# A change to a kernel

A Trainium2 kernel in raw Bass. Each change is traced through the code before it is run; then its result is given, and at the end why.

## The inputs

From the reference program:

~~~python
kernel_name = 'mk_adj_resnorm_d1_adj_r2_350559'
_drawn_inputs = setup_inputs
def setup_inputs(seed: int=0):
    np.random.seed(seed)
    _w = jnp.asarray
    def _rec_inputs():
        import jax
        import jax.numpy as jnp
        _gk = jax.random.key(seed)
        x = -0.006082 + 1.001 * jax.random.normal(jax.random.fold_in(_gk, 1), (32, 256, 64), jnp.float32)
        _a = jax.random.bernoulli(jax.random.fold_in(_gk, 2), 0.0078125, (32, 256, 256))
        _a = jnp.logical_or(_a, jnp.swapaxes(_a, -1, -2))
        _a = jnp.logical_or(_a, jnp.eye(256, dtype=bool))
        _af = _a.astype(jnp.float32)
        _af = _af * jax.random.uniform(jax.random.fold_in(_gk, 3), (32, 256, 256), jnp.float32, 0.05, 4.42607)
        adj = _af
        return (x, adj)
    x, adj = _rec_inputs()
    def _L0_gnn_setup():
        import jax, jax.numpy as jnp
        import numpy as np
        key = jax.random.key(seed)
        ks = jax.random.split(key, 6)
        B, N, F, H, O = (2, 256, 64, 192, 64)
        x = jax.random.normal(ks[0], (B, N, F), dtype=jnp.float32)
        adj = jax.random.normal(ks[1], (B, N, N), dtype=jnp.float32)
        W1 = jax.random.normal(ks[2], (2 * F, H), dtype=jnp.float32) * (1.0 / np.sqrt(2 * F))
        b1 = jax.random.normal(ks[3], (H,), dtype=jnp.float32) * 0.02
        W2 = jax.random.normal(ks[4], (H, O), dtype=jnp.float32) * (1.0 / np.sqrt(H))
        b2 = jax.random.normal(ks[5], (O,), dtype=jnp.float32) * 0.02
        return {'x': x, 'adj': adj, 'W1': W1, 'b1': b1, 'W2': W2, 'b2': b2}
    _L0_gnn_all = _L0_gnn_setup()
    _L0_gnn_in = {k: v for k, v in _L0_gnn_all.items() if k in ('W1', 'b1', 'W2', 'b2')}
    del _L0_gnn_all
    return {'x': x, 'adj': adj, 'L0_gnn_W1': _L0_gnn_in['W1'], 'L0_gnn_b1': _L0_gnn_in['b1'], 'L0_gnn_W2': _L0_gnn_in['W2'], 'L0_gnn_b2': _L0_gnn_in['b2']}
def setup_inputs(seed=0):
    import zlib
    import numpy as np
    out = dict(_drawn_inputs(seed))
    spreads = {}
    factors = {'L0_gnn_b1': 3.735}
    for name, (base, spread) in spreads.items():
        noise = np.random.default_rng([zlib.crc32(name.encode()), seed]).standard_normal(out[name].shape)
        drawn = base * np.exp(spread * noise) if base else spread * noise
        out[name] = jnp.asarray(drawn.astype(out[name].dtype))
    for name, factor in factors.items():
        out[name] = (out[name] * factor).astype(out[name].dtype)
    return out
~~~

## The kernel

This version passes the check below. Parts that the changes do not touch are left out, as marked.

~~~python
from contextlib import ExitStack
from itertools import groupby
import numpy as np
import concourse.bass as bass
from concourse import mybir
ALU = mybir.AluOpType
ACT = mybir.ActivationFunctionType
F32 = mybir.dt.float32
BF16 = mybir.dt.bfloat16
F16 = mybir.dt.float16
I32 = mybir.dt.int32
AX = mybir.AxisListType
GRAPHS, N, F, H, O = 32, 256, 64, 192, 64
EPS = 1e-5
P = 128
NT = N // P
PAIRS = GRAPHS // 2
HT = H - P
TILES = 2 * NT
# ... lines 20 to 25 left out
SMALL, NSMALL = 10, 7
CAPS = [128, 128, 128, 116, 96, 68, 48, 28, 28] + [SMALL] * NSMALL
BIG_SLOTS = len(CAPS) - NSMALL
# ... lines 29 to 43 left out
def segments_of(tile, index):
    if tile == "tail" and index == 0:
# ... lines 46 to 48 left out
    for b in [index] if tile == "main" else REGIONS[index]:
        for cap, slots in groupby(BLOCKS[b], key=lambda s: CAPS[s]):
            slots = list(slots)
            out.append((groups, base, WIDTH[b], place(slots[0])[1], len(slots), cap))
        base += groups * WIDTH[b]
    return out
UNITS = [(tile, index, segments_of(tile, index)) for tile, index in (
# ... lines 56 to 62 stand in the diff
    return BLOCKS[block][-1] + 1
def adds_of(unit):
    return sum(1 if cap == SMALL else n for *_, n, cap in UNITS[unit][2])
# ... lines 66 to 68 left out
ADDS = {tile: sum(adds_of(i) for i in range(NU) if UNITS[i][0] == tile) for tile in ("main", "tail")}
NHOT = BIG_SLOTS + 1
GENERAL_STEPS = 7
CONSTS = {}
def constants():
    p = np.arange(P)[:, None]
    node = np.arange(TILES * P)[None, :] % P
    arrays = dict(
# ... lines 77 to 82 left out
        row=(np.float16, dict(
            tie_row=(P - 1 - node) / P,
            neg_given=np.array([[-slots_given(r) for r in range(P)] * TILES]))),
# ... lines 86 to 89 left out
        general=(np.float32, dict(
            marks=np.broadcast_to(MARK + np.arange(N)[None, :], (P, N)),
            iota=np.broadcast_to(np.arange(N)[None, :], (P, N)))),
# ... lines 93 to 95 left out
        at = 0
# ... lines 97 to 101 left out
WEIGHTS = dict(w1a=(0, 2 * H), w1b=(2 * H, 2 * H), b1m=(4 * H, 1), b1t=(4 * H + 1, 1), w2m=(4 * H + 2, O),
# ... lines 103 to 106 left out
        both = np.zeros((2, P // 2, 2, a.shape[1]), np.float32)
# ... lines 108 to 117 left out
    def __init__(self, i, offset, general=False):
# ... lines 119 to 121 left out
        self.side = offset % 2
        self.data = 2 * i + offset
        self.general = general
        self.i, self.offset = i, offset
    def follows(self, k):
        return not isinstance(self.n, int) or self.n >= k
    def at(self, distance):
        return Pair(self.i, self.offset + distance, self.general)
def build(nc, x, xT, adj, weights, half, row, single, general_consts, out):
# ... lines 131 to 133 left out
    with ExitStack() as ctx:
        def sb(name, shape, dt=F32):
            return ctx.enter_context(nc.sbuf_tensor(name, shape, dt))
        def bank(name):
            return ctx.enter_context(nc.psum_tensor(name, [P, 512], F32))
        def sem(name):
            return ctx.enter_context(nc.semaphore(name))
        def both(name, shape, dt=F32):
            return [sb(f"{name}{s}", shape, dt) for s in range(2)]
# ... lines 143 to 149 left out
        tie_row, neg_given = row_pad[:, 0:TILES * P], row_pad[:, TILES * P:2 * TILES * P]
        before, small_marks = const("before"), const("small_marks")
        ident = sb("ident", [P, P], BF16)
        ones = sb("ones", [P, 512], BF16)
# ... lines 154 to 180 left out
        x_sb = both("x_sb", [P, TILES, F])
        xT_sb = both("xT_sb", [P, N])
        mask = both("mask", [P, TILES, N], BF16)
        deg = both("deg", [P, TILES])
        deg16 = both("deg16", [P, TILES], BF16)
        neg_key = sb("neg_key", [P, TILES])
        rank = sb("rank", [P, TILES])
        junk2 = sb("junk2", [P, TILES, P], BF16)
# ... lines 189 to 195 stand in the diff
        over_sum = sb("over_sum", [1, 1])
        over_int = sb("over_int", [1, 1], I32)
        xb = both("xb", [P, TILES, F])
        db = both("db", [P, TILES, F])
# ... lines 200 to 211 left out
        small_sum, small_sum_t = sb("small_sum", [P, TILES, SMALL]), sb("small_sum_t", [P, NT, SMALL])
# ... lines 213 to 217 left out
        rstd = sb("rstd", [P, TILES])
        centred = sb("centred", [P, TILES, O])
# ... lines 220 to 226 stand in the diff
        rows_cleared = sem("rows_cleared")
        weights_loaded = sem("weights_loaded")
# ... lines 229 to 239 left out
        deg16_ready, neg_keys_ready = sem("deg16_ready"), sem("neg_keys_ready")
        keys_ready = sem("keys_ready")
        ranks_ready = sem("ranks_ready")
        perm_ready = sem("perm_ready")
        maskT_ready = sem("maskT_ready")
        maskT_copied = sem("maskT_copied")
        slots_ready = sem("slots_ready")
        slots_copied = sem("slots_copied")
        excess_ready = sem("excess_ready")
        over_ready = sem("over_ready")
# ... lines 250 to 254 left out
        u_ready, u_copied = sem("u_ready"), sem("u_copied")
        v_ready, vh_ready = sem("v_ready"), sem("vh_ready")
        vl_ready = sem("vl_ready")
        sums_started = sem("sums_started")
        hot_ready = sem("hot_ready")
        seeded = sem("seeded")
# ... lines 261 to 263 left out
        permT_ready, permT_copied = sem("permT_ready"), sem("permT_copied")
        y_ready, y_copied = sem("y_ready"), sem("y_copied")
        z_ready, z_added = sem("z_ready"), sem("z_added")
# ... lines 267 to 283 left out
        def general_loop(eng, body, after=None):
# ... lines 285 to 311 left out
            def body(pair, first=False):
                load_adj(pair)
                load_xT(pair.at(-1))
                load_x(pair)
                if not first:
                    store(pair.at(-5))
# ... lines 318 to 448 left out
        def _(eng):
            eng.wait_ge(weights_ready, 1)
            eng.activation(idle_act[:, :], ones32[:, 0:1], ACT.Sqrt)
            def copy_degrees(pair):
                eng.wait_ge(degrees_ready, TILES * (pair.n + 1))
                if pair.follows(2):
                    eng.wait_ge(excess_ready, pair.n - 1)
                eng.copy(deg16[pair.side][:, :], deg[pair.side][:, :]).then_inc(deg16_ready, 1)
            def ranks(pair):
                eng.wait_ge(keys_ready, pair.n + 1)
                eng.wait_ge(neg_keys_ready, pair.n + 1)
                if pair.follows(1):
                    eng.wait_ge(perm_ready, pair.n)
                for c in range(TILES):
                    last = eng.activation(junk2[:, c, :], bx0[:, c * P:c * P + P], ACT.Sign,
                                          bias=neg_key[:, c:c + 1], accum_out=rank[:, c:c + 1])
                last.then_inc(ranks_ready, 1)
            def high_x(pair):
                eng.wait_ge(x_loaded[pair.side], 16 * (pair.half + 1))
                if pair.follows(1):
                    eng.wait_ge(xs_ready, pair.n)
                eng.copy(xh[:, :, :], x_sb[pair.side][:, :, :]).then_inc(xh_ready, 1)
            def middle_x(pair):
                eng.wait_ge(xr_ready, pair.n + 1)
                eng.copy(xm[:, :, :], xr[:, :, :]).then_inc(xm_ready, 1)
            def copy_maskT(pair):
                for g, b in enumerate((bx1, bx2)):
                    eng.wait_ge(maskT_ready, 2 * pair.n + g + 1)
                    if pair.follows(1):
                        eng.wait_ge(slots_ready, 2 * (pair.n - 1) + g + 1)
# ... lines 479 to 494 stand in the diff
                    eng.wait_ge(u_ready, 2 * pair.n)
                eng.copy(xs[:, :], bx2[:, 0:N]).then_inc(xs_copied, 1)
            def copy_u(pair):
                if not pair.general and pair.follows(2):
                    eng.wait_ge(sums_started, 3 * (pair.n - 1))
                eng.wait_ge(u_ready, 2 * pair.n + 1)
                eng.activation(um[pair.side][:, :, :].rearrange("p c r -> p (c r)"), bx0[:, :], ACT.Identity,
                               bias=b1ms[:, 0:1]).then_inc(u_copied, 1)
                eng.wait_ge(u_ready, 2 * pair.n + 2)
                eng.activation(ut[pair.side][:, :, :].rearrange("p t r -> p (t r)"), bx1[:, 0:N], ACT.Identity,
                               bias=b1ts[:, 0:1]).then_inc(u_copied, 1)
            def high_v(pair, g):
                eng.wait_ge(v_ready, 2 * pair.n + g + 1)
                if not pair.general and pair.follows(2):
                    eng.wait_ge(gathered, NU * (pair.n - 1))
                b = (bx1, bx2)[g]
                eng.copy(vh[pair.side][:, g * NT:g * NT + NT, :].rearrange("p t h -> p (t h)"),
                         b[:, 0:NT * H]).then_inc(vh_ready, 1)
            def copy_permT(pair):
                eng.wait_ge(permT_ready, pair.n + 1)
# ... lines 515 to 521 stand in the diff
                    eng.wait_ge(z_ready, pair.n)
                eng.copy(y_sb[:, :, :].rearrange("p t o -> p (t o)"), by[:, 0:TILES * O]).then_inc(y_copied, 1)
            def seed(pair, unit):
                tile, _, segments = UNITS[unit]
                eng.wait_ge(u_copied, 2 * (pair.n + 1))
                if unit >= BANKS:
                    released(pair, unit - BANKS)
                elif pair.follows(1):
                    released(pair.at(-1), max(u for u in range(NU) if u % BANKS == unit))
                else:
                    eng.wait_ge(banks_set, BANKS)
                for segment in segments:
                    groups, _, _, _, slots, cap = segment
# ... lines 535 to 537 left out
                    eng.copy(view(segment, ring[unit % BANKS]), u).then_inc(seeded, 1)
# ... lines 539 to 544 left out
            def deviation(pair):
                eng.wait_ge(moments_ready, TILES * (pair.n + 1))
                if pair.follows(1):
                    eng.wait_ge(rstd_ready, pair.n)
                eng.activation(std[:, :], moments[:, :, 1:2].rearrange("p c one -> p (c one)"), ACT.Sqrt,
                               bias=const("eps")).then_inc(std_ready, 1)
            def body(pair, order=True, prepare=True, turn=True, finish=True, settle=True):
                new, old, second = pair.at(1), pair.at(-1), pair.at(2)
# ... lines 553 to 602 stand in the diff
            eng.wait_ge(consts_loaded["half"], 16)
# ... lines 604 to 622 stand in the diff
                body(Pair(i, 0))
                body(Pair(i, 1))
            body(Pair(0, PAIRS - 2), order=False)
            body(Pair(0, PAIRS - 1), order=False, prepare=False)
            body(Pair(0, PAIRS), order=False, prepare=False, turn=False)
            body(Pair(0, PAIRS + 1), order=False, prepare=False, turn=False, finish=False)
            def general(pair):
                body(pair.at(-2), prepare=False, turn=False, finish=False, settle=False)
# ... lines 631 to 636 left out
        def _(eng):
# ... lines 638 to 642 left out
            def turn_x_max():
                eng.wait_ge(scale_step, X_CHUNKS + 2)
                eng.matmul(ring[1][0:1, 0:P], x_max1[:, :], const("ident32"), start=True, stop=True).then_inc(x_turned, 1)
            def spread_x_top():
                eng.wait_ge(scale_step, X_CHUNKS + 4)
                eng.matmul(ring[2][:, 0:1], ones32[0:1, :], x_top[:, :], start=True, stop=True).then_inc(x_top_spread, 1)
            def set_banks():
                eng.wait_ge(scale_step, X_CHUNKS + 5)
                for b in ring:
                    eng.matmul(b[:, :], ones[:, 0:P], ones[:, :], start=True, stop=True).then_inc(banks_set, 1)
# ... lines 653 to 659 stand in the diff
                                      ident[:, :], start=False, stop=(c == TILES - 1), skip_group_check=True)
                last.then_inc(keys_ready, 1)
            def turn_masks(pair):
                eng.wait_ge(perm_ready, pair.n + 1)
                if pair.follows(1):
                    eng.wait_ge(vl_ready, 2 * pair.n)
                for g, b in enumerate((bx1, bx2)):
                    for k in range(NT):
                        for t in range(NT):
                            at = k * N + t * P
                            last = eng.matmul(b[:, at:at + P], mask[pair.side][:, g * NT + t, k * P:k * P + P],
# ... lines 671 to 686 stand in the diff
                    eng.matmul(b[:, N:2 * N], ones[:, 0:P], maskT[:, g * NT, :], start=True, stop=False)
                    eng.matmul(b[:, N:2 * N], before[:, :], maskT[:, g * NT + 1, :], start=False,
                               stop=True).then_inc(slots_ready, 1)
            def sort_x(pair):
                eng.wait_ge(xl_ready, pair.n + 1)
                eng.wait_ge(maskT_copied, 2 * pair.n + 2)
                parts = (xh, xm, xl)
                for t in range(NT):
                    for s, part in enumerate(parts):
                        for g in range(2):
                            last = eng.matmul(bx2[g * F:g * F + F, t * P:t * P + P], part[:, g * NT + t, :],
# ... lines 698 to 704 stand in the diff
                eng.wait_ge(slots_copied, 2 * pair.n + 1)
                for g in range(2):
                    last = eng.matmul(bx0[:, g * N:g * N + N], w1ab[:, g * P:g * P + P], xs[:, :], start=True,
                                      stop=True)
                last.then_inc(u_ready, 1)
                eng.wait_ge(slots_copied, 2 * pair.n + 2)
                eng.matmul(bx1[:, 0:N], w1ab[:, 2 * P:2 * H], xs[:, :], start=True, stop=True).then_inc(u_ready, 1)
            def hidden_v(pair):
                if not pair.follows(1):
                    eng.wait_ge(weights_ready, 10)
                eng.wait_ge(xT_loaded[pair.side], 16 * (pair.half + 1))
                eng.wait_ge(u_copied, 2 * (pair.n + 1))
                for t in range(NT):
                    for g, b in enumerate((bx1, bx2)):
                        rows = slice(g * F, g * F + F)
                        last = eng.matmul(b[:, t * H:t * H + H], xT_sb[pair.side][rows, t * P:t * P + P],
                                          w1n[rows, :], start=True, stop=True)
# ... lines 722 to 735 stand in the diff
                    for tile in ("main", "tail"):
                        eng.wait_ge(added[tile], ADDS[tile] * (pair.n + 1))
                if pair.follows(1):
                    eng.wait_ge(z_added, pair.n)
                for t in range(NT):
                    to = by[:, t * 2 * O:(t + 1) * 2 * O]
                    for g in range(2):
                        eng.matmul(to[:, g * O:g * O + O], sm[pair.side][:, g * NT + t, :], w2ms[:, :],
                                   start=(g == 0), stop=False, skip_group_check=True)
                    last = eng.matmul(to, st[pair.side][:, t, :], w2ts[:, :, :].rearrange("p g o -> p (g o)"),
                                      start=False, stop=True, skip_group_check=True)
                last.then_inc(y_ready, 1)
            def unsort_y(pair):
                eng.wait_ge(y_copied, pair.n + 1)
                eng.wait_ge(permT_copied, pair.n + 1)
                for g in range(2):
                    for t in range(NT):
                        at = TILES * O + (g * NT + t) * O
                        last = eng.matmul(by[:, at:at + O], permT[pair.side][:, g * NT + t, :],
                                          y_sb[:, t * 2 + g, :], start=True, stop=True)
                last.then_inc(z_ready, 1)
            def gather_into(side, b, tile, selection, n, seeds=True):
                steps = [(k, part) for k in range(NT) for part in (vh, vl)]
                if tile == "main":
                    for g in range(2):
                        for s, (k, part) in enumerate(steps):
                            last = eng.matmul(b[:, g * n:g * n + n], part[side][:, g * NT + k, 0:P],
                                              selection(g * NT + k), start=(s == 0 and not seeds),
                                              stop=(s == len(steps) - 1), skip_group_check=True)
                else:
                    for s, (k, part) in enumerate(steps):
                        for g in range(2):
                            last = eng.matmul(b[g * HT:g * HT + HT, 0:n], part[side][:, g * NT + k, P:H],
# ... lines 769 to 771 left out
            def gather(pair, unit):
# ... lines 773 to 775 left out
                eng.wait_ge(hot_ready, NHOT * pair.n + min(last_slot(unit), NHOT))
                eng.wait_ge(seeded, NSEED * pair.n + SEEDS_BEFORE[unit + 1])
                b = ring[unit % BANKS]
                region, at = region_of(index) if tile == "main" else (index, 0)
                n = NT * WIDTH[index] if tile == "main" else REGION_COLS[index]
                def selection(c):
# ... lines 782 to 856 stand in the diff
        def _(eng):
            eng.memset(over_sum[:, :], 0.0).then_inc(over_added, 1)
            eng.memset(ones32[:, :], 1.0).then_inc(weights_ready, 1)
            eng.memset(ones[:, :], 1.0).then_inc(consts_ready, 1)
# ... lines 861 to 867 stand in the diff
                                      ALU.add, accum_out=deg[pair.side][:, c:c + 1]).then_inc(degrees_ready, 1)
            def permutation(pair):
                eng.wait_ge(ranks_ready, pair.n + 1)
                if pair.follows(2):
                    eng.wait_ge(permT_ready, pair.n - 1)
                for c in range(TILES):
                    last = eng.tensor_scalar(perm[pair.side][:, c, :], signs, rank[:, c:c + 1], None,
                                             ALU.is_equal)
                last.then_inc(perm_ready, 1)
            def low_v(pair, g):
                eng.wait_ge(vh_ready, 2 * pair.n + g + 1)
                if not pair.general and pair.follows(2):
                    eng.wait_ge(gathered, NU * (pair.n - 1))
                c = slice(g * NT, g * NT + NT)
                eng.scalar_tensor_tensor(out=vl[pair.side][:, c, :].rearrange("p t h -> p (t h)"),
                                         in0=(bx1, bx2)[g][:, 0:NT * H], scalar=1.0,
                                         in1=vh[pair.side][:, c, :].rearrange("p t h -> p (t h)"),
                                         op0=ALU.mult, op1=ALU.subtract).then_inc(vl_ready, 1)
# ... lines 886 to 894 left out
            def scale_weights(next_one):
# ... lines 896 to 919 left out
                eng.tensor_scalar(w1ab[:, :], w1s[:, :], up, None, ALU.mult).then_inc(weights_ready, 1)
                eng.tensor_scalar(b1ms[:, :], b1m, up, None, ALU.mult).then_inc(weights_ready, 1)
                eng.tensor_scalar(b1ts[:, :], b1t, up, None, ALU.mult).then_inc(weights_ready, 1)
                for g in range(2):
                    rows = slice(g * F, g * F + F)
                    for to, at, n in ((0, g * P, P), (P, 2 * P + g * HT, HT)):
                        eng.tensor_scalar(w1n[rows, to:to + n], w1b[rows, at:at + n], up[rows, :], -1.0, ALU.mult,
                                          ALU.mult).then_inc(weights_ready, 1)
                eng.tensor_scalar(w2ms[:, :], w2m, down[:, 0:1], None, ALU.mult).then_inc(weights_ready, 1)
                eng.tensor_scalar(w2ts[:, :, :], w2t, down[:, 0:1], None, ALU.mult).then_inc(weights_ready, 1)
            def start_sums(pair):
                eng.wait_ge(u_copied, 2 * (pair.n + 1))
                eng.wait_ge(excess_ready, pair.n + 1)
                if not pair.general:
                    eng.wait_ge(over_ready, pair.n + 1)
# ... lines 935 to 937 left out
                if pair.general:
                    eng.memset(sm[side][:, :, :], 0.0).then_inc(sums_started, 2)
                    eng.memset(st[side][:, :, :], 0.0).then_inc(sums_started, 1)
# ... lines 941 to 952 stand in the diff
                    eng.wait_ge(slots_copied, 2 * (pair.n + 1))
                    if pair.follows(2):
                        eng.wait_ge(gathered, NU * (pair.n - 1))
                side = pair.side
                for s in range(first, last):
                    block, off = place(s)
                    region, at = region_of(block)
# ... lines 960 to 975 stand in the diff
                            small_marks[:, :].rearrange("p (s r) -> p s r", r=SMALL).unsqueeze(1)
                            .broadcast_to([P, TILES * NT, NSMALL, SMALL]),
                            ALU.is_equal).then_inc(hot_ready, 1)
            def add(pair, unit, segment=0, part=0):
# ... lines 980 to 982 left out
                if unit < 2:
                    eng.wait_ge(sums_started, 3 * (pair.n + 1))
                done = ADDS_BEFORE[unit] + sum(n for *_, n, _ in segments[:segment]) + part
                v = view(segments[segment], ring[unit % BANKS])
                to = first_ranks((sm if tile == "main" else st)[pair.side], segments[segment])
# ... lines 988 to 990 left out
                eng.scalar_tensor_tensor(out=to, in0=v, scalar=0.0, in1=to, op0=ALU.max,
                                         op1=ALU.add).then_inc(added[tile], 1)
            def small_views(pair, unit):
# ... lines 994 to 996 left out
                to = (sm if main else st)[pair.side][:, :, 0:SMALL]
                return view(segments[-1], ring[unit % BANKS]), of[:, :, :, :], part[:, :, :], to, 0 if main else 1
            def clamp_small(pair, unit):
                v, of, _, _, k = small_views(pair, unit)
                eng.wait_ge(gathered, NU * pair.n + unit + 1)
                if pair.follows(1):
                    eng.wait_ge(reduced, 2 * (pair.n - 1) + k + 1)
                eng.tensor_scalar(of, v, 0.0, None, ALU.max).then_inc(clamped, 1)
# ... lines 1005 to 1046 left out
                    eng.wait_ge(normed, pair.n)
                eng.reciprocal(rstd[:, :], std[:, :]).then_inc(rstd_ready, 1)
# ... lines 1049 to 1098 stand in the diff
                add_small(pair, 9)
                if finish:
                    statistics(old)
                    statistics_complete(old)
                add_small(pair, 10)
# ... lines 1104 to 1110 stand in the diff
            eng.wait_ge(consts_loaded["half"], 16)
            eng.tensor_copy(ident[:, :], const("ident16")).then_inc(consts_ready, 1)
            absolute_weights()
            chunk_max(0)
            permutation(first)
            for c in range(1, X_CHUNKS):
# ... lines 1117 to 1128 stand in the diff
                body(Pair(i, 0))
                body(Pair(i, 1))
            body(Pair(0, PAIRS - 2), order=False)
            body(Pair(0, PAIRS - 1), order=False, prepare=False)
            inverse_deviation(Pair(0, PAIRS - 2))
            settle_alone(Pair(0, PAIRS - 1))
            inverse_deviation(Pair(0, PAIRS - 1))
            def general(pair):
# ... lines 1137 to 1146 left out
                tail = general_tmp[1][:, 0:N]
                eng.wait_ge(consts_loaded["general"], 16)
                with eng.Fori(0, N) as s:
                    number = pair.data * N + s
                    done = number * GENERAL_STEPS
                    mark = const("marks")[:, bass.ds(s, 1)]
# ... lines 1153 to 1170 stand in the diff
                    eng.scalar_tensor_tensor(out=sf, in0=general_tmp[0][:, :], scalar=0.0, in1=sf,
                                             op0=ALU.max, op1=ALU.add).then_inc(general_step, 1)
                    eng.scalar_tensor_tensor(out=stf, in0=tail, scalar=0.0, in1=stf,
                                             op0=ALU.max, op1=ALU.add).then_inc(general_step, 1)
# ... lines 1175 to 1196 left out
~~~

## The check

Each version is built for the chip and then run in the instruction-level simulator with its race detector on. The run must end, and the outputs must be finite and agree with the reference within bounds. A version can fail by a data race, a semaphore race, a deadlock, NaN or inf, wrong values, a read of memory that it has not written, or a refusal by the build. The simulator fills memory that was never written with NaN and refuses most reads of bytes that still belong to an earlier tile.

## Change 1, to the kernel above

~~~diff
--- before.py
+++ after.py
@@ -56,7 +56,7 @@
     ("main", 0), ("tail", 0), ("main", 1), ("main", 2), ("tail", 1), ("main", 3),
     ("main", 4), ("tail", 2), ("main", 5), ("main", 6), ("tail", 3))]
 NU = len(UNITS)
-BANKS = 3
+BANKS = 4
 def last_slot(unit):
     tile, index, _ = UNITS[unit]
     block = index if tile == "main" else REGIONS[index][-1]
@@ -189,7 +189,7 @@
         perm = both("perm", [P, TILES, P], BF16)
         permT = both("permT", [P, TILES, P])
         maskT = sb("maskT", [P, TILES, N], BF16)
-        slotT = sb("slotT", [P, TILES, N], F16)
+        slotT = both("slotT", [P, TILES, N], F16)
         hot = both("hot", [P, HOT_COLS], BF16)
         excess_junk = sb("excess_junk", [1, 2 * N])
         over = sb("over", [1, 1])
@@ -220,7 +220,7 @@
         general_tmp = [sb(f"general_tmp{i}", [P, 512]) for i in range(2)]
         idle, idle_act = sb("idle", [P, 1]), sb("idle_act", [P, 1])
         o_sb = both("o_sb", [P, TILES, O])
-        bx0, bx1, bx2, bx3 = (bank(f"bx{i}") for i in range(4))
+        bx0, bx1, bx2 = (bank(f"bx{i}") for i in range(3))
         by = bank("by")
         ring = [bank(f"ring{i}") for i in range(BANKS)]
         consts_loaded = {name: sem(f"{name}_loaded") for name in (*cst, "row")}
@@ -479,16 +479,16 @@
                     eng.copy(maskT[:, g * NT:g * NT + NT, :].rearrange("p t r -> p (t r)"),
                              b[:, :]).then_inc(maskT_copied, 1)
             def copy_slots(pair):
-                if not pair.general and pair.follows(1):
-                    eng.wait_ge(hot_ready, NHOT * pair.n)
+                if not pair.general and pair.follows(2):
+                    eng.wait_ge(hot_ready, NHOT * (pair.n - 1))
                 for g, b in enumerate((bx0, bx1)):
                     eng.wait_ge(slots_ready, 2 * pair.n + g + 1)
-                    eng.copy(slotT[:, g * NT:g * NT + NT, :].rearrange("p t r -> p (t r)"),
+                    eng.copy(slotT[pair.side][:, g * NT:g * NT + NT, :].rearrange("p t r -> p (t r)"),
                              b[:, :]).then_inc(slots_copied, 1)
             def look_over(pair):
                 eng.wait_ge(excess_ready, pair.n + 1)
                 eng.wait_ge(over_added, pair.n + 1)
-                eng.activation(excess_junk[:, :], bx3[0:1, :], ACT.Relu, accum_out=over[:, :]).then_inc(over_ready, 1)
+                eng.activation(excess_junk[:, :], bx0[0:1, :], ACT.Relu, accum_out=over[:, :]).then_inc(over_ready, 1)
             def copy_xs(pair):
                 eng.wait_ge(xs_ready, pair.n + 1)
                 if pair.follows(1):
@@ -515,7 +515,7 @@
                 if pair.follows(2):
                     eng.wait_ge(z_ready, pair.n - 1)
                 eng.copy(permT[pair.side][:, :, :].rearrange("p c n -> p (c n)"),
-                         bx3[:, :].bitcast(BF16)[:, 0:TILES * P]).then_inc(permT_copied, 1)
+                         by[:, :].bitcast(BF16)[:, 0:TILES * P]).then_inc(permT_copied, 1)
             def copy_y(pair):
                 eng.wait_ge(y_ready, pair.n + 1)
                 if pair.follows(1):
@@ -553,50 +553,49 @@
                 accumulate = turn and not pair.general
                 if turn:
                     copy_permT(pair)
-                if accumulate:
-                    seed(pair, 3)
-                if prepare:
-                    copy_maskT(new)
-                if accumulate:
-                    seed(pair, 4)
-                if settle:
-                    deviation(pair.at(-2))
-                if prepare and not pair.general:
-                    look_over(new)
-                if accumulate:
-                    seed(pair, 5)
-                if prepare:
-                    copy_slots(new)
                 if order:
                     copy_degrees(second)
                 if accumulate:
+                    seed(pair, 4)
+                if prepare:
+                    copy_xs(new)
+                if settle:
+                    deviation(pair.at(-2))
+                if accumulate:
+                    seed(pair, 5)
+                if order:
+                    ranks(second)
+                if accumulate:
                     seed(pair, 6)
-                if prepare:
-                    copy_xs(new)
-                if order:
-                    high_x(second)
-                if accumulate:
-                    seed(pair, 7)
                 if prepare:
                     copy_u(new)
                 if finish:
                     copy_y(old)
                 if accumulate:
-                    seed(pair, 8)
-                if order:
-                    ranks(second)
+                    seed(pair, 7)
+                if prepare and not pair.general:
+                    look_over(new)
                 if prepare:
                     high_v(new, 0)
                     high_v(new, 1)
                 if accumulate:
+                    seed(pair, 8)
+                if order:
+                    high_x(second)
+                    copy_maskT(second)
+                if accumulate:
                     seed(pair, 9)
+                if order:
+                    middle_x(second)
+                if accumulate:
                     seed(pair, 10)
                 if order:
-                    middle_x(second)
+                    copy_slots(second)
                 if prepare and not pair.general:
                     seed(new, 0)
                     seed(new, 1)
                     seed(new, 2)
+                    seed(new, 3)
             first, next_one = Pair(0, 0), Pair(0, 1)
             copy_degrees(first)
             high_x(first)
@@ -604,19 +603,22 @@
             ranks(first)
             middle_x(first)
             copy_maskT(first)
-            look_over(first)
             copy_slots(first)
+            copy_degrees(next_one)
             copy_xs(first)
-            copy_degrees(next_one)
+            ranks(next_one)
             copy_u(first)
             seed(first, 0)
+            look_over(first)
             high_v(first, 0)
             high_v(first, 1)
             seed(first, 1)
             seed(first, 2)
+            seed(first, 3)
             high_x(next_one)
-            ranks(next_one)
+            copy_maskT(next_one)
             middle_x(next_one)
+            copy_slots(next_one)
             body(first, finish=False, settle=False)
             body(next_one, settle=False)
             with eng.Fori(1, PAIRS // 2 - 1) as i:
@@ -653,7 +655,7 @@
             def keys(pair):
                 eng.wait_ge(deg16_ready, pair.n + 1)
                 if pair.follows(1):
-                    eng.wait_ge(u_copied, 2 * pair.n)
+                    eng.wait_ge(slots_copied, 2 * pair.n)
                 eng.matmul(bx0[:, :], ones[:, 0:P], tie_row, start=True, stop=False, skip_group_check=True)
                 for c in range(TILES):
                     last = eng.matmul(bx0[:, c * P:c * P + P], deg16[pair.side][:, c:c + 1].to_broadcast([P, P]),
@@ -671,16 +673,19 @@
                                               perm[pair.side][:, g * NT + t, :], start=True, stop=True)
                     last.then_inc(maskT_ready, 1)
             def excesses(pair):
-                if pair.follows(1):
-                    eng.wait_ge(permT_copied, pair.n)
+                eng.wait_ge(u_copied, 2 * pair.n + 1)
                 if not pair.general:
-                    eng.matmul(bx3[:, :], ones[:, 0:P], neg_given, start=True, stop=False, skip_group_check=True)
+                    eng.matmul(bx0[:, :], ones[:, 0:P], neg_given, start=True, stop=False, skip_group_check=True)
                 for c in range(TILES):
-                    last = eng.matmul(bx3[:, c * P:c * P + P], deg16[pair.side][:, c:c + 1].to_broadcast([P, P]),
+                    last = eng.matmul(bx0[:, c * P:c * P + P], deg16[pair.side][:, c:c + 1].to_broadcast([P, P]),
                                       perm[pair.side][:, c, :], start=pair.general,
                                       stop=(pair.general or c == TILES - 1), skip_group_check=True)
                 last.then_inc(excess_ready, 1)
             def number_slots(pair):
+                if pair.follows(1):
+                    eng.wait_ge(sums_started, 3 * pair.n)
+                    if not pair.general:
+                        eng.wait_ge(over_ready, pair.n)
                 for g, b in enumerate((bx0, bx1)):
                     eng.wait_ge(maskT_copied, 2 * pair.n + g + 1)
                     eng.matmul(b[:, 0:N], before[:, :], maskT[:, g * NT, :], start=True, stop=True)
@@ -698,7 +703,8 @@
                                               perm[pair.side][:, g * NT + t, :], start=(s == 0),
                                               stop=(s == len(parts) - 1), skip_group_check=True)
                 last.then_inc(xs_ready, 1)
-            def hidden_u(pair):
+            def hidden_u(pair, ranked):
+                eng.wait_ge(ranks_ready, ranked)
                 if not pair.follows(1):
                     eng.wait_ge(weights_ready, 4)
                 eng.wait_ge(xs_copied, pair.n + 1)
@@ -722,14 +728,14 @@
                         if t == NT - 1:
                             last.then_inc(v_ready, 1)
             def turn_perm(pair):
-                eng.wait_ge(sums_started, 3 * (pair.n + 1))
-                if not pair.general:
-                    eng.wait_ge(over_ready, pair.n + 1)
-                to = bx3[:, :].bitcast(BF16)
+                if pair.follows(2):
+                    eng.wait_ge(z_added, pair.n - 1)
+                to = by[:, :].bitcast(BF16)
                 for c in range(TILES):
                     last = eng.transpose(to[:, c * P:c * P + P], perm[pair.side][:, c, :], ident[:, :])
                 last.then_inc(permT_ready, 1)
-            def project(pair):
+            def project(pair, turned):
+                eng.wait_ge(permT_copied, turned)
                 if pair.general:
                     eng.wait_ge(general_step, (pair.data + 1) * (N * GENERAL_STEPS))
                 else:
@@ -782,75 +788,77 @@
                     c0 = REGION_START[region] + c * REGION_COLS[region] + at
                     return hot[pair.side][:, c0:c0 + n]
                 gather_into(pair.side, b, tile, selection, n).then_inc(gathered, 1)
-            def prepare_all(pair):
-                turn_masks(pair)
-                excesses(pair)
-                if not pair.follows(1):
-                    turn_x_max()
-                number_slots(pair)
-                if not pair.follows(1):
-                    spread_x_top()
-                sort_x(pair)
-                if not pair.follows(1):
-                    set_banks()
-                hidden_u(pair)
-                hidden_v(pair)
             def body(pair, order=True, prepare=True, finish=True):
                 new, old, second = pair.at(1), pair.at(-1), pair.at(2)
                 gather(pair, 0)
                 turn_perm(pair)
-                if prepare:
-                    turn_masks(new)
                 gather(pair, 1)
                 if prepare:
+                    sort_x(new)
+                if order:
+                    keys(second)
+                gather(pair, 2)
+                if finish:
+                    project(old, pair.n + 1)
+                gather(pair, 3)
+                if prepare:
+                    hidden_u(new, second.n + 1 if order else new.n + 1)
+                gather(pair, 4)
+                if prepare:
                     excesses(new)
-                gather(pair, 2)
-                if prepare:
-                    number_slots(new)
-                gather(pair, 3)
-                if prepare:
-                    sort_x(new)
-                gather(pair, 4)
+                    hidden_v(new)
+                gather(pair, 5)
                 if finish:
-                    project(old)
-                gather(pair, 5)
-                if prepare:
-                    hidden_u(new)
+                    unsort_y(old)
                 gather(pair, 6)
                 if order:
-                    keys(second)
+                    turn_masks(second)
                 gather(pair, 7)
-                if prepare:
-                    hidden_v(new)
                 gather(pair, 8)
-                if finish:
-                    unsort_y(old)
+                if order:
+                    number_slots(second)
                 gather(pair, 9)
                 gather(pair, 10)
-            keys(Pair(0, 0))
+            first, next_one = Pair(0, 0), Pair(0, 1)
+            keys(first)
             add_weights_up()
-            prepare_all(Pair(0, 0))
-            keys(Pair(0, 1))
-            body(Pair(0, 0), finish=False)
-            body(Pair(0, 1))
+            turn_masks(first)
+            turn_x_max()
+            number_slots(first)
+            spread_x_top()
+            keys(next_one)
+            sort_x(first)
+            set_banks()
+            hidden_u(first, 2)
+            excesses(first)
+            hidden_v(first)
+            turn_masks(next_one)
+            number_slots(next_one)
+            body(first, finish=False)
+            body(next_one)
             with eng.Fori(1, PAIRS // 2 - 1) as i:
                 body(Pair(i, 0))
                 body(Pair(i, 1))
             body(Pair(0, PAIRS - 2), order=False)
             body(Pair(0, PAIRS - 1), order=False, prepare=False)
-            project(Pair(0, PAIRS - 1))
+            project(Pair(0, PAIRS - 1), PAIRS)
             unsort_y(Pair(0, PAIRS - 1))
             def general(pair):
                 keys(pair)
-                prepare_all(pair)
+                turn_masks(pair)
+                number_slots(pair)
+                sort_x(pair)
+                hidden_u(pair, pair.n + 1)
+                excesses(pair)
+                hidden_v(pair)
+                turn_perm(pair)
                 with eng.Fori(0, N) as s:
                     eng.wait_ge(vl_ready, 2 * (pair.n + 1))
                     eng.wait_ge(general_hot, pair.data * N + s + 1)
                     gather_into(pair.side, ring[0], "main", lambda c: hot[0][:, c * N:c * N + N], N, seeds=False)
                     gather_into(pair.side, ring[1], "tail", lambda c: hot[0][:, c * N:c * N + N], N, seeds=False
                                 ).then_inc(general_gathered, 1)
-                project(pair)
-                turn_perm(pair)
+                project(pair, pair.n + 1)
                 unsort_y(pair)
             general_loop(eng, general)
         @block.vector
@@ -861,7 +869,8 @@
             def masks(pair, g):
                 eng.wait_ge(adj_loaded[pair.side], 16 * (pair.half + 1))
                 if pair.follows(2):
-                    eng.wait_ge(excess_ready, pair.n - 1)
+                    eng.wait_ge(maskT_ready, 2 * (pair.n - 1))
+                    eng.wait_ge(deg16_ready, pair.n - 1)
                     eng.wait_ge(db_ready, pair.n - 1)
                 for c in range(g * NT, g * NT + NT):
                     eng.tensor_scalar(mask[pair.side][:, c, :], adj_sb[pair.side][:, c, :], 0.0, 0.0, ALU.is_gt,
@@ -941,12 +950,12 @@
                     return
                 eng.scalar_tensor_tensor(out=sm[side][:, :, :].rearrange("p c r -> p (c r)"),
                                          in0=um[side][:, :, :].rearrange("p c r -> p (c r)"), scalar=0.0,
-                                         in1=bx3[:, :], op0=ALU.max, op1=ALU.mult).then_inc(sums_started, 1)
+                                         in1=bx0[:, :], op0=ALU.max, op1=ALU.mult).then_inc(sums_started, 1)
                 for g in range(2):
                     rows = slice(g * HT, g * HT + HT)
                     eng.scalar_tensor_tensor(out=st[side][rows, :, :].rearrange("p t r -> p (t r)"),
                                              in0=ut[side][rows, :, :].rearrange("p t r -> p (t r)"), scalar=0.0,
-                                             in1=bx3[rows, g * N:g * N + N], op0=ALU.max,
+                                             in1=bx0[rows, g * N:g * N + N], op0=ALU.max,
                                              op1=ALU.mult).then_inc(sums_started, 1)
             def selections(pair, first, last):
                 if first == 0:
@@ -960,16 +969,16 @@
                     n = CAPS[s]
                     c0, c1 = REGION_START[region], REGION_START[region] + TILES * REGION_COLS[region]
                     to = hot[side][:, c0:c1].rearrange("p (c w) -> p c w", c=TILES)[:, :, at:at + NT * WIDTH[block]]
-                    slots = slotT[:, :, :].rearrange("p c (t r) -> p c t r", r=P)[:, :, :, 0:n]
+                    slots = slotT[pair.side][:, :, :].rearrange("p c (t r) -> p c t r", r=P)[:, :, :, 0:n]
                     if s < BIG_SLOTS:
                         if n == P:
-                            slots = slotT[:, :, :]
+                            slots = slotT[pair.side][:, :, :]
                         else:
                             to = to.rearrange("p c (t w) -> p c t w", t=NT)[:, :, :, off:off + n]
                         eng.tensor_scalar(to, slots, float(MARK + s), None, ALU.is_equal).then_inc(hot_ready, 1)
                     else:
                         to = hot[side][:, c0:c1].rearrange("p (c w) -> p c w", w=WIDTH[block])[:, :, off:]
-                        slots = slotT[:, :, :].rearrange("p c (t r) -> p (c t) r", r=P)[:, :, 0:SMALL]
+                        slots = slotT[pair.side][:, :, :].rearrange("p c (t r) -> p (c t) r", r=P)[:, :, 0:SMALL]
                         eng.tensor_tensor(
                             to.rearrange("p c (s r) -> p c s r", r=SMALL),
                             slots.unsqueeze(2).broadcast_to([P, TILES * NT, NSMALL, SMALL]),
@@ -1049,50 +1058,55 @@
             def body(pair, order=True, prepare=True, finish=True, settle=True):
                 new, old, older, second = pair.at(1), pair.at(-1), pair.at(-2), pair.at(2)
                 add(pair, 0)
+                if order:
+                    masks(second, 0)
                 add(pair, 1, 0, 0)
                 if order:
-                    masks(second, 0)
+                    masks(second, 1)
                 add(pair, 2)
-                add(pair, 1, 0, 1)
-                if order:
-                    masks(second, 1)
-                add(pair, 3)
-                add(pair, 4, 0)
                 if settle:
                     inverse_deviation(older)
+                if prepare:
+                    selections(new, 0, 1)
+                add(pair, 1, 0, 1)
+                if prepare:
+                    selections(new, 1, 2)
+                add(pair, 3)
+                if prepare:
+                    selections(new, 2, 3)
+                add(pair, 4, 0)
+                if order:
+                    permutation(second)
                 add(pair, 5)
                 add(pair, 4, 1)
                 if prepare:
-                    selections(new, 0, 1)
+                    low_v(new, 0)
                 add(pair, 6)
                 if prepare:
-                    selections(new, 1, 2)
+                    low_v(new, 1)
                 add(pair, 7, 0)
                 if prepare:
-                    selections(new, 2, 3)
+                    start_sums(new)
                 add(pair, 8, 0)
                 add(pair, 7, 1)
+                if prepare:
+                    selections(new, 3, 4)
                 add(pair, 8, 1)
                 add(pair, 7, 2)
                 if prepare:
-                    selections(new, 3, 5)
-                    start_sums(new)
+                    selections(new, 4, 5)
                 add(pair, 9, 0, 0)
                 add(pair, 10, 0, 0)
                 if prepare:
-                    low_v(new, 0)
+                    selections(new, 5, 6)
                 add(pair, 9, 0, 1)
+                clamp_small(pair, 9)
                 add(pair, 10, 0, 1)
-                clamp_small(pair, 9)
                 clamp_small(pair, 10)
                 if prepare:
-                    low_v(new, 1)
-                if order:
-                    permutation(second)
+                    selections(new, 6, 8)
                 reduce_small(pair, 9)
                 reduce_small(pair, 10)
-                if prepare:
-                    selections(new, 5, 7)
                 if finish:
                     add_residual(old)
                     z_complete(old)
@@ -1104,7 +1118,7 @@
                 if finish:
                     moment(old)
                 if prepare:
-                    selections(new, 7, NHOT)
+                    selections(new, 8, NHOT)
             first, next_one = Pair(0, 0), Pair(0, 1)
             masks(first, 0)
             masks(first, 1)
@@ -1117,12 +1131,11 @@
                 chunk_max(c)
             scale_weights(next_one)
             selections(first, 0, 3)
+            permutation(next_one)
             start_sums(first)
-            selections(first, 3, 8)
             low_v(first, 0)
             low_v(first, 1)
-            selections(first, 8, NHOT)
-            permutation(next_one)
+            selections(first, 3, NHOT)
             body(first, finish=False, settle=False)
             body(next_one, settle=False)
             with eng.Fori(1, PAIRS // 2 - 1) as i:
@@ -1153,18 +1166,18 @@
                     slot = const("iota")[:, bass.ds(s, 1)]
                     eng.wait_ge(slots_copied, 2 * (pair.n + 1))
                     eng.wait_ge(sums_started, 3 * (pair.n + 1))
-                    eng.tensor_scalar(hot[0][:, 0:TILES * N].rearrange("p (c n) -> p c n", n=N), slotT[:, :, :], mark, None,
+                    eng.tensor_scalar(hot[0][:, 0:TILES * N].rearrange("p (c n) -> p c n", n=N), slotT[pair.side][:, :, :], mark, None,
                                       ALU.is_equal).then_inc(general_hot, 1)
                     eng.wait_ge(general_gathered, number + 1)
                     eng.tensor_tensor(general_tmp[0][:, :], ring[0][:, :], uf, ALU.add).then_inc(general_step, 1)
                     eng.tensor_tensor(tail, ring[1][:, 0:N],
                                       ut[side][:, :, :].rearrange("p t r -> p (t r)"), ALU.add).then_inc(general_step, 1)
                     eng.wait_ge(general_step, done + 2)
-                    eng.scalar_tensor_tensor(out=general_tmp[0][:, :], in0=bx3[:, :], scalar=slot, in1=general_tmp[0][:, :],
+                    eng.scalar_tensor_tensor(out=general_tmp[0][:, :], in0=bx0[:, :], scalar=slot, in1=general_tmp[0][:, :],
                                              op0=ALU.is_gt, op1=ALU.mult).then_inc(general_step, 1)
                     for g in range(2):
                         rows = slice(g * HT, g * HT + HT)
-                        eng.scalar_tensor_tensor(out=tail[rows, :], in0=bx3[rows, g * N:g * N + N],
+                        eng.scalar_tensor_tensor(out=tail[rows, :], in0=bx0[rows, g * N:g * N + N],
                                                  scalar=slot[rows, :], in1=tail[rows, :],
                                                  op0=ALU.is_gt, op1=ALU.mult).then_inc(general_step, 1)
                     eng.wait_ge(general_step, done + 5)
~~~

### Trace

Step 1. The hunks in order.
- `BANKS` 3 to 4: ring banks, `banks_set`, and the seed/release distance.
- `slotT` becomes two buffers.
- `bx3` goes.
- ACT: `copy_slots` waits one pair less on `hot_ready`; `look_over` reads `bx0`; `copy_permT` reads `by`; body and prologue are reordered.
- PE: new waits in `keys`, `excesses`, `number_slots`, `hidden_u`, `turn_perm`, `project`; body, prologue and `general` are reordered.
- DVE: `masks` waits on `maskT_ready` and `deg16_ready`; `start_sums` and the general path read `bx0`; `selections` reads `slotT[pair.side]`; body and prologue are reordered.

Step 2. Space. PSUM was 4 bx + by + 3 ring = 8 banks and is now 3 + 1 + 4 = 8, which fits. SBUF grows by 4·256·2 = 2048 bytes per partition. The total cannot be formed from the printed lines.

Step 3. Life of `bx0`. PE order in body n is keys(n+2), hidden_u(n+1), excesses(n+1), number_slots(n+2), then keys(n+3) in body n+1.
- keys(n+2) overwrites slots of n+1: `wait_ge(slots_copied, 2 * pair.n)` = 2(n+2), which covers them.
- hidden_u(n+1) overwrites the keys: `ranks_ready` >= n+3, so ranks(n+2) is over.
- excesses(n+1) overwrites u: `u_copied` >= 2(n+1)+1 is the main copy.
- number_slots(n+2) overwrites the excess, read by DVE and ACT: `sums_started` >= 3(n+2) and `over_ready` >= n+2.
Could ACT and DVE read this bank together? `start_sums` waits for `over_ready` n+2 first, so look_over has ended.

Step 4. `bx1` and `bx2`. turn_masks(n+2) waits `vl_ready` >= 2(n+2), so v of n+1 is consumed; low_v itself follows high_v through `vh_ready`. Slots g=1 enter `bx1` after `maskT_copied` 2(n+2)+2. sort_x(n+1) enters `bx2` after `maskT_copied` 2(n+1)+2. hidden_u's tail enters `bx1` after `slots_copied` 2(n+1)+2. hidden_v has both u copies, and `xs_copied` was waited for in hidden_u. All are ordered.

Step 5. `by` now carries permT. 512 bf16 are 1024 bytes, the columns 0:256 where y lies; z is 256:512. turn_perm(n) waits `z_added` >= n-1, so z of n-2 was read, and y before it, through unsort_y's `y_copied`. project(n-1) waits `permT_copied` >= n+1 before overwriting permT(n). The transposes clear the bank's written bits, but project starts each t with `start=(g == 0)`, and nothing accumulates across.
Question: in body 1 neither `follows(2)` nor a project in body 0 guards turn_perm(1) against copy_permT(0). PE passed keys(2) in body 0 on `deg16_ready` 3. That increment belongs to copy_degrees(2), after copy_permT(0) on ACT, whose queue the Trainium skill calls strict FIFO. gather(1,0) also needs seeds of pair 1, later still. permT(0) is therefore read.

Step 6. SBUF buffers.
- copy_slots(n+2) writes the side of n; `hot_ready` >= NHOT(n+1) means the selections of n are done.
- maskT stays single; copy_maskT(n+2) waits `slots_ready` of n+1.
- masks(n+2) overwrites mask and deg of n: `maskT_ready` >= 2(n+1), `deg16_ready` >= n+1, `db_ready` >= n+1. The neg_key reader of deg precedes ranks(n), perm(n) and so maskT(n).
- deg16 is still guarded by `excess_ready` >= n+1 in copy_degrees(n+2).
- permutation(n+2) waits `permT_ready` >= n+1; perm's other PE readers for n stand earlier on PE.

Step 7. Ring. Seeds 4 to 10 wait for units 0 to 6. seed(new, 0..3) waits for units 8, 9, 10 and 7. `set_banks` loops over four ring banks and the first seeds wait `banks_set` 4. The order of adds per tile is unchanged (main 0,2,3,5,6,8,9; tail 1,4,7,10), so `ADDS_BEFORE` holds. The body of `released` is left out.

Step 8. Deadlock, middle body n.
- DVE add 0, masks, add(1,0,0), masks. ACT copy_permT(n), copy_degrees(n+2). PE sort_x(n+1), keys(n+2), gather 2: all inputs stem from body n-1 or these lines.
- ACT seed 4 (add 0), copy_xs, deviation(n-2) (moments from body n-1), seed 5, which needs add(1,0,1). DVE reaches that after add 2, inverse_deviation and selections. Neither needs ranks.
- ranks(n+2) releases hidden_u(n+1), then gather 4 and add(4,0), then permutation(n+2).
- seed 6 (add 2), copy_u, excesses, hidden_v, gather 5. copy_y(n-1) has project before it; seed 7 needs add 3. look_over and high_v release low_v(new,0).
- gather 6 comes before turn_masks(n+2), so low_v(new,1), behind add 6, releases it; gather 7 follows.
- number_slots(n+2) needs start_sums(n+1), which follows add(7,0) and so only gather 7, already issued. It also needs copy_maskT, after seed 8, which needs add(4,1).
- seed 9 needs add 5, seed 10 needs add 6. No cycle.

Step 9. The engine that makes `neg_keys_ready`, `xr_ready` and `xl_ready` is not printed. ACT now runs ranks(n+2) before high_x(n+2), where it was the reverse. If that engine made xr before neg_key, it would hang. Its lines are left out, so no finding can rest on them; ranks still follows deviation(n-2), so a rstd consumer ahead of neg_key would be served.

Step 10. Prologue. PE: keys(0), turn_masks(0), number_slots(0), keys(1), sort_x(0), hidden_u(0,2). keys(1) needs `slots_copied` 2 and `deg16_ready` 2; ACT does copy_slots(0) then copy_degrees(1). ACT ranks(1) needs `perm_ready` 1. DVE permutation(1) comes before start_sums(0), which look_over(0) serves after seed(0,0). turn_masks(1) gets `vl_ready` 2 before DVE's remaining selections. number_slots(1) needs `sums_started` 3 and `over_ready` 1; both come.

Step 11. Epilogue. Body 14 has `order=False`: hidden_u(15, 16) meets ranks_ready 16. Body 15 does project(14,16), then project(15,16); copy_permT(15) gives 16. ACT deviation(14) needs moments 60 from DVE body 15 and `rstd_ready` 14; copy_y(15) then feeds settle_alone(15). Selections 0-1,1-2,2-3,3-4,4-5,5-6,6-8,8-10 make NHOT = 10.

Step 12. General path. PE: keys, masks, slots, x, u, excess, v, turn_perm. ACT body(pair-2) gives degrees, ranks, high_x, maskT, middle_x, slots in a matching order. `bx0` keeps the excess through the loop, since nothing printed writes it there. Some calls are left out.

Step 13. No fault was found in the printed lines. The riskiest new access is permT in `by`, closed by `eng.wait_ge(permT_copied, turned)` and `z_added`; next is excess in `bx0`, closed by `sums_started` and `over_ready` in number_slots. The remaining doubt is the unseen order behind `neg_keys_ready`. The forecast is a pass.

Verdict before the run: it passes the check (chance of passing: 79 in 100).

### Result

The version passed the check.

## Why change 1 passed

A near version failed with a data race:

~~~text
PsumBankConflict: PSUM bank conflict (core 0): PE WRITE(ring0) and the earlier Activation WRITE(ring0) both use PSUM bank 4, partitions 0-31, and nothing orders them: the earlier instruction is Activation instruction #66 and engine PE is only synchronized with Activation instructions through #65.
Prior Instruction I-655 : ACT TensorCopy wait:S[added_main]>=7 out=[dt.float32@ring0_set:[[512, 128], [1, 512]]] in=[dt.float32@um1_set:[[512, 128], [1, 512]]]  update:S[seeded]++1
[cut]
~~~

From that version to this one:

~~~diff
--- before.py
+++ after.py
@@ -593,8 +593,8 @@
                     copy_slots(second)
                 if prepare and not pair.general:
-                    seed(new, 3)
                     seed(new, 0)
                     seed(new, 1)
                     seed(new, 2)
+                    seed(new, 3)
             first, next_one = Pair(0, 0), Pair(0, 1)
             copy_degrees(first)
~~~

The place most easily broken is the extra early seed that `BANKS = 4` brings. `gather` waits with `eng.wait_ge(seeded, NSEED * pair.n + SEEDS_BEFORE[unit + 1])`. That is a running count, so it means "unit's own copies are done" only if ACT seeds units in number order. In this version the body issues `seed(new, 0)`, 1, 2, 3 and the next body 4 to 10; the prologue also runs 0 to 3.

The near version put `seed(new, 3)` ahead of `seed(new, 0)` at the end of the body. Its increments then count toward the threshold of `gather(new, 0)`, which can pass before the last copy into ring0 is covered. The message shows this: an ACT copy from `um1`, hence an odd pair, into `ring0`, and its wait `added_main>=7` is the seven main adds of pair 0 through unit 8, so it is `seed` for pair 1, unit 0, instruction #66, while PE is synchronized only through #65. The later PE write to ring0 is unordered with it. The message prints the ACT instruction but cuts off PE's; likely it is the first matmul of `gather` for pair 1, unit 0.

The deciding rule is in the code: the threshold counts seeds in unit order. The message confirms it. The Trainium skill separately says that a TensorE write and a ScalarE access to one bank and quadrant at once raise a collision error. The passing version's chip behaviour is not run.

The trace in hindsight. The forecast was right. Step 7 bears on the case and stops short: it has the releases right (units 8, 9, 10 and 7 for seeds 0 to 3) and mentions the unchanged order of adds, but never compares the order of seeds with the `seeded` threshold in `gather`, which is what the near version broke. Steps 3 to 6 and 8 close the bank, buffer and deadlock risks with printed waits, and recount correctly. Step 9 left open the engine behind `neg_keys_ready`; the pass settles that the order does not hang in the simulator. Steps 7, 9 and 12 touch left-out lines: the body of `released`, that engine, and some general calls. The general path's execution is not shown by the result.

To carry over. When a change adds a ring bank or moves an early fill, check that the producer still issues its fills in the order that a cumulative semaphore threshold assumes, besides checking each bank's release.
